# A change to a kernel

A Trainium2 kernel in raw Bass. Each change is traced through the code before it is run; then its result is given, and at the end why.

## The inputs

The reference program's inputs, by name, type and shape:

~~~text
x: float32 [64, 64, 256]
cond_512: float32 [64, 128]
itok_BxS_0_999: int32 [64, 64]
itok_BxS_0_4: int32 [64, 64]
cond_64: float32 [64, 64]
fside_Bx32_0: float32 [64, 32]
mask_BxS_ik0: int32 [64, 64]
L0_cond_down_project: float32 [256, 64]
L0_cond_down_gamma: float32 [128, 64]
L0_cond_down_beta: float32 [128, 64]
L0_cond_up_project: float32 [64, 256]
L0_cond_up_gamma: float32 [128, 256]
L0_cond_up_beta: float32 [128, 256]
L1_cond_W_dec: float32 [128, 7710]
L1_cond_b_dec: float32 [7710]
L1_cond_V: float32 [30, 256]
L2_cond_k_aff_w: float32 [256, 128]
L2_cond_k_aff_b: float32 [256]
L2_cond_k_w: float32 [256, 256]
L2_cond_k_b: float32 [256]
L2_cond_o_aff_w: float32 [256, 128]
L2_cond_o_aff_b: float32 [256]
L2_cond_o_w: float32 [256, 256]
L2_cond_o_b: float32 [256]
L3_cond_pw_g: float32 [250, 256]
L3_cond_pw_b: float32 [250, 256]
L3_cond_cp_g: float32 [5, 256]
L3_cond_cp_b: float32 [5, 256]
L3_cond_tm_g: float32 [5, 256]
L3_cond_tm_b: float32 [5, 256]
L3_cond_ms_g: float32 [3, 256]
L3_cond_ms_b: float32 [3, 256]
L3_cond_mem_W1: float32 [128, 256]
L3_cond_mem_b1: float32 [256]
L3_cond_mem_W2: float32 [256, 256]
L3_cond_mem_b2: float32 [256]
L3_cond_mem_g: float32 [256]
L3_cond_mem_be: float32 [256]
L3_cond_noi_W1: float32 [64, 256]
L3_cond_noi_b1: float32 [256]
L3_cond_noi_W2: float32 [256, 256]
L3_cond_noi_b2: float32 [256]
L3_cond_noi_g: float32 [256]
L3_cond_noi_be: float32 [256]
L3_cond_res_W1: float32 [32, 256]
L3_cond_res_b1: float32 [256]
L3_cond_res_W2: float32 [256, 256]
L3_cond_res_b2: float32 [256]
L3_cond_res_g: float32 [256]
L3_cond_res_be: float32 [256]
L3_cond_int_W1: float32 [1536, 256]
L3_cond_int_b1: float32 [256]
L3_cond_int_W2: float32 [256, 256]
L3_cond_int_b2: float32 [256]
L3_cond_int_g: float32 [256]
L3_cond_int_be: float32 [256]
L3_cond_aw: float32 [6]
~~~

## The kernel

This version passes the check below. Parts that the changes do not touch are left out, as marked.

~~~python
from contextlib import ExitStack
import concourse.bass as bass
from concourse import mybir
F32 = mybir.dt.float32
BF16 = mybir.dt.bfloat16
I32 = mybir.dt.int32
ALU = mybir.AluOpType
ACT = mybir.ActivationFunctionType
AX = mybir.AxisListType
B, S, D = 64, 64, 256
CB = 8
N = CB * S
NC = B // CB
NT = N // 128
NH, HD = 16, 16
H0 = 64
K1 = 30
NP = 3
TERMS = ((0, 0), (0, 1), (1, 0), (1, 1), (0, 2), (2, 0))
LN_EPS = 1e-5
DEMOD_EPS = 1e-8
SCALE = HD ** -0.5
QG = 16
MLPS = ("mem", "noi", "res")
def build(nc, t, out):
    ctx = ExitStack()
    with ctx:
        def sb(name, shape, dt=F32):
            return ctx.enter_context(nc.sbuf_tensor(name, shape, dt))
        def sem(name):
            return ctx.enter_context(nc.semaphore(name))
        ident = sb("ident", [128, 128])
        batch_eye = sb("batch_eye", [128, B])
        rowclass = sb("rowclass", [128, 1])
        neghalf = sb("neghalf", [128, 128])
        ones3 = sb("ones3", [3, 128], BF16)
        w_down = sb("w_down", [128, 2, 128])
        w_up = sb("w_up", [H0, D + H0])
# ... lines 39 to 43 left out
        v1 = sb("v1", [K1, D])
        kwT = sb("kwT", [128, 2, D])
        owT = sb("owT", [128, 2, D])
        style = sb("style", [128, 2, 2, B])
        demod = sb("demod", [128, 2, 2, B])
        cols = sb("cols", [128, 14])
        w1 = sb("w1", [128, 12, D])
        w2 = sb("w2", [128, 2, D])
        tables = sb("tables", [24, 4 * D], BF16)
        b2_parts = sb("b2_parts", [3, D], BF16)
        last_gb = sb("last_gb", [128, 2, D])
        vec_rows = sb("vec_rows", [B, D])
        pw_idx = sb("pw_idx", [128, NC * NT], I32)
        pw_now = sb("pw_now", [128, NT], I32)
        bd = sb("bd", [128, 128, NP, S], BF16)
        bd_f32 = bd[:, :, :, :].rearrange("p a c b -> p (a c b)").bitcast(F32)
        w_dec = bd_f32[:, 0:K1 * (D + 1)].rearrange("p (k i) -> p k i", k=K1)
        xin = sb("xin", [128, NT, D])
        xT = sb("xT", [128, 2, N])
# ... lines 63 to 66 left out
        x0 = sb("x0", [128, 2, N])
        u_chunk = sb("u_chunk", [128, 2, CB, 32])
        u1 = sb("u1", [K1, N])
        ys = sb("ys", [128, 2, N])
        x1 = sb("x1", [128, 2, N])
        kx = sb("kx", [128, 2, N])
# ... lines 73 to 76 left out
        ex = sb("ex", [128, NH, S])
        ep = sb("ep", [128, NH, NP, S], BF16)
        rz = sb("rz", [128, 4, QG])
        av = sb("av", [128, HD, S])
        attnT = sb("attnT", [128, 2, N])
        tT = sb("tT", [128, 2, N])
        tmp_o, th = tT, tT
        x1r = sb("x1r", [128, 2, N])
        x2T = sb("x2T", [128, 2, N])
        x2k = sb("x2k", [128, NT, D])
        stats = sb("stats", [128, 3, NT, 6])
        mv = sb("mv", [128, 3, NT, 2])
        ve = sb("ve", [128, 3, NT])
        rstd = sb("rstd", [128, 3, NT])
        xn = sb("xn", [128, NT, D])
        h1 = sb("h1", [128, NT, D])
        pwgb = sb("pwgb", [128, NT, 2 * D])
        xnT = sb("xnT", [128, 2, N])
        hnT = sb("hnT", [128, 2, N])
        idx_rows = sb("idx_rows", [24, N], I32)
        onehot = sb("onehot", [24, N], BF16)
# ... lines 98 to 107 stand in the diff
        dgam = xnT[:, 0, 192:256]
        dbet = xnT[:, 0, 256:320]
        bdec = xnT[:, 1, 0:60].rearrange("p (a k) -> p a k", a=2)
        bdec_last = xnT[0:K1, 1, 64:65]
        aw = xnT[:, 1, 72:78]
        awx = xnT[:, 1, 80:96]
        tabT = xnT[:, 1, 96:122].rearrange("p (a r) -> p a r", a=2)
        style2 = xnT[:, 1, 128:384].rearrange("p (l a b) -> p l a b", l=2, a=2)
        ugam = hnT[:, 0, 0:D]
# ... lines 117 to 140 stand in the diff
        P01, P23 = pp[:, 0:1024], pp[:, 1024:2048]
        P2, P3 = pp[:, 1024:1536], pp[:, 1536:2048]
        kx_dram = nc.dram_tensor("kx_dram", [CB, HD, NH, NP * S], BF16, kind="Internal").ap()
        av_dram = nc.dram_tensor("av_dram", [CB, NH, HD, S], F32, kind="Internal").ap()
# ... lines 145 to 160 stand in the diff
        d_td = sem("keys_loaded"); d_bdk = sem("key_blocks_loaded"); d_v = sem("values_loaded")
        d_exw = sem("exp_stored"); d_bde = sem("exp_blocks_loaded"); d_ow = sem("av_stored"); d_or = sem("attnT_loaded")
        d_idx = sem("indices_loaded"); d_pw = [sem(f"pw_gathered{i}") for i in range(NT)]; d_out = sem("out_stored")
        p_xT = sem("p_xT"); p_down = sem("p_down"); p_db = sem("p_db"); p_up = sem("p_up"); p_ub = sem("p_ub")
# ... lines 165 to 183 left out
        def after(eng, s, c, n=1):
            if isinstance(c, int) and c < 0:
                return
            eng.wait_ge(s, (c + 1) * n)
# ... lines 188 to 195 left out
        def by_batch2(ap):
# ... lines 197 to 205 stand in the diff
            step(NC - 1, NC - 2, NC - 3)
# ... lines 207 to 248 stand in the diff
                    sp.dma_start(u_chunk[:, :, :, :].rearrange("p i b k -> p i (b k)"),
                                 u_dram[:, :, bass.ds(a * CB * 32, CB * 32)]).then_inc(d_u, 16)
# ... lines 251 to 288 left out
                if a is not None:
# ... lines 290 to 295 stand in the diff
                                     td[r, :, :, :].rearrange("p h c s -> p h (c s)")).then_inc(d_bdk, 16)
# ... lines 297 to 308 left out
                if a is not None:
# ... lines 310 to 316 stand in the diff
            sp.wait_ge(d_ow, 16 * NC)
            sp.wait_ge(d_exw, 16 * NC)
        @block.gpsimd
        def _(gp):
# ... lines 321 to 324 left out
            gp.memset(vt[:, HD:HD + 1, 0:1, :], 1.0).then_inc(s_const, 1)
            gp.memset(vt[:, HD:HD + 1, 1:NP, :], 0.0).then_inc(s_const, 1)
            gp.memset(src5[:, 2 * D:3 * D], 0.0).then_inc(s_const, 1)
            gp.memset(src3[:, 0:2 * D], 0.0).then_inc(s_const, 1)
# ... lines 329 to 344 stand in the diff
                gp.tensor_scalar(ve[:, i, :], mv[:, i, :, 1], LN_EPS, None, ALU.add).then_inc(g_ve[i], 1)
# ... lines 346 to 351 stand in the diff
                                     per_batch2(style[:, 1, :, :], d), ALU.mult).then_inc(g_ao, 1)
                    after(gp, d_idx, d, 32)
                    after(gp, p_hid, d - 1)
# ... lines 355 to 360 stand in the diff
                    gp.tensor_tensor(x2k[:, :, :], x2k[:, :, :],
# ... lines 362 to 367 stand in the diff
                    gp.tensor_copy(pw_now[:, :], pw_idx[:, bass.ds(b * NT, NT)]).then_inc(g_pw, 1)
# ... lines 369 to 374 left out
                if d is not None:
                    rsqrt(2, d)
                    after(gp, v_yg, d)
                    after(gp, g_x2b, d)
# ... lines 379 to 385 stand in the diff
            pe.wait_ge(s_load, LOADED)
            pe.wait_ge(s_const, 12)
# ... lines 388 to 391 left out
            for l in range(2):
                for a in range(2):
                    q = 256 + 64 * (2 * l + a)
                    mm(ph[:, q:q + 64], affT[:, l, 128 * a:128 * a + 128], condT, start=True, stop=True)
# ... lines 396 to 452 stand in the diff
                        ins = mm(dst[:, 512 * o:512 * o + 512], w[:, k, 128 * o:128 * o + 128], x[:, k, :],
                                 start=(k == 0), stop=(k == 1))
                ins.then_inc(s, 1)
# ... lines 456 to 479 left out
            def values(q, b):
# ... lines 481 to 486 left out
                for g in range(QG):
                    o = 512 * (q % 2) + (HD + 1) * g
                    for n, (p, r) in enumerate(TERMS):
                        ins = mm(pk[:, o:o + HD + 1], bd[:, :, p, QG * q + g], vt[:, :, r, QG * q + g],
                                 start=(n == 0), stop=(n == len(TERMS) - 1))
                ins.then_inc(p_av, 1)
            def step(a, b, d):
                if a is not None:
# ... lines 495 to 505 stand in the diff
                    after(pe, v_av, b - 1, 4)
# ... lines 507 to 513 left out
                if a is not None:
                    after(pe, a_act0, a)
                    for o in range(2):
# ... lines 517 to 522 stand in the diff
                    after(pe, v_row_mid, a)
                    after(pe, v_t2, a)
                    for o in range(2):
# ... lines 526 to 534 stand in the diff
                    after(pe, d_u, a, 16)
                    for q in range(CB):
                        for k in range(2):
                            ins = mm(P2[0:32, S * q:S * q + S], u_chunk[:, k, q, :], x0[:, k, S * q:S * q + S],
                                     start=(k == 0), stop=(k == 1))
                    ins.then_inc(p_u, 1)
                if d is not None:
# ... lines 542 to 544 left out
                    for j in range(NT):
                        for f in range(2):
# ... lines 547 to 552 stand in the diff
                        q = 3 * D + 128 * o
                        mm(ph[:, 512 * o:512 * o + 512], tables[:, q:q + 128], onehot[:, :], start=True, stop=False,
# ... lines 555 to 604 left out
                if d is not None:
                    after(pe, v_hid, d)
                    for j in range(NT):
                        o = ph[:, D * j:D * j + D]
                        for k in range(2):
# ... lines 610 to 631 stand in the diff
                    fn(xT[:, :, :], halves(P01), ACT.Copy).then_inc(a_xT, 1)
                    after(act, v_t2, a)
                    fn(act0, t1, ACT.Relu).then_inc(a_act0, 1)
# ... lines 635 to 658 left out
                if d is not None:
                    after(act, p_hnT, d)
                    after(act, p_hid, d - 1)
                    fn(hnT[:, :, :], halves(P23), ACT.Copy).then_inc(a_hnT, 1)
                    after(act, p_hid, d)
# ... lines 664 to 670 stand in the diff
            seq = [0]
            def ordered(ins):
                seq[0] += 1
# ... lines 674 to 687 stand in the diff
            cp(ug[:, :, :], ph[:, 128:256].rearrange("p (a b) -> p a b", a=2))
            for l in range(2):
                for a in range(2):
                    q = 256 + 64 * (2 * l + a)
                    ts(style[:, l, a, :], ph[:, q:q + 64], cols[:, 4 * l + a:4 * l + a + 1], None, ALU.add)
# ... lines 693 to 758 stand in the diff
                after(ve_, v_bn[i], c, NT)
                settled(ve_)
                for j in range(NT):
                    ve_.bn_aggr(mv[:, i, j, :], stats[:, i, j, :]).then_inc(v_mv[i], 1)
# ... lines 763 to 768 left out
            def quotients(q, b):
# ... lines 770 to 773 left out
                ve_.reciprocal(rz[:, q, :], pkq[:, HD, :]).then_inc(v_rz, 1)
                ve_.wait_ge(v_rz, 4 * b + q + 1)
                tt(av[:, :, QG * q:QG * q + QG], pkq[:, 0:HD, :],
# ... lines 777 to 782 stand in the diff
                       per_batch(batch_eye[64:128, :], 64, a), ALU.mult).then_inc(v_row_in, 1)
                    tt(by_batch(t1), by_batch(P2[0:H0, :]), per_batch(dg[:, :], H0, a), ALU.mult
                       ).then_inc(v_t1, 1)
# ... lines 786 to 791 stand in the diff
                    tt(by_batch2(x0[:, :, :]), by_batch2(halves(P01)), per_batch2(ug[:, :, :], a), ALU.mult
# ... lines 793 to 795 left out
                if b is not None:
# ... lines 797 to 799 left out
                    after(ve_, v_max, b)
# ... lines 801 to 806 stand in the diff
                if b is not None:
                    after(ve_, a_ep0, b)
# ... lines 809 to 814 stand in the diff
                    after(ve_, d_x1r, d, 16)
# ... lines 816 to 818 left out
                if b is not None:
# ... lines 820 to 825 stand in the diff
# ... lines 826 to 835 left out
                if d is not None:
# ... lines 837 to 843 left out
                    tt(h1[:, :, :], h1[:, :, :], pwgb[:, :, D:2 * D], ALU.add).then_inc(v_h1, 1)
                    after(ve_, v_h1, d)
                    moments(1, h1, d)
# ... lines 847 to 852 stand in the diff
# ... lines 853 to 883 left out
                if d is not None:
# ... lines 885 to 888 left out
# ... lines 889 to 895 stand in the diff
# ... lines 896 to 902 left out
    w_dec = g["L1_cond_W_dec"].reshape(128, D + 1, K1)
    b_dec = g["L1_cond_b_dec"].reshape(D + 1, K1)
    rowclass = np.zeros((128, 1), f)
# ... lines 906 to 910 left out
        "batch_eye": np.tile(np.eye(B, dtype=f), (2, 1)),
# ... lines 912 to 940 left out
~~~

## The check

Each version is built for the chip and then run in the instruction-level simulator with its race detector on. The run must end, and the outputs must be finite and agree with the reference within bounds. A version can fail by a data race, a semaphore race, a deadlock, NaN or inf, wrong values, a read of memory that it has not written, or a refusal by the build. The simulator fills memory that was never written with NaN and refuses most reads of bytes that still belong to an earlier tile. The race detector takes semaphore waits and drains, with what follows from them, as order. Queue order serves between TensorE's matmuls and transposes, except in the row-tile case below; on another engine it does not order a compute instruction's write after an earlier compute instruction's read, whatever the distance. It also counts as data races, when nothing orders them, two engines on one PSUM bank and 32-partition quadrant, reads included; two matmuls from different row tiles of one tiling mode into one bank and quadrant; and two Pool instructions in which different Q7 cores both read or both write the same 16 partitions, the cores being counted from each operand's start partition. A wait on an engine's compute instruction covers its earlier compute instructions. Most reads of SBUF or PSUM bytes last written under another tensor's name are refused, padding included.

## Change 1, to the kernel above

~~~diff
--- before.py
+++ after.py
@@ -98,10 +98,10 @@
         ind = sb("ind", [B, N])
         hid = sb("hid", [128, 2, N])
         yn = h1
-        ex_flat = ex[:, :, :].rearrange("p a b -> p (a b)")
-        av_flat = av[:, :, :].rearrange("p a b -> p (a b)")
-        u_pieces = [xT, x0, x1, ys]
-        u_piece = [u[:, :, :].rearrange("p a n -> p (a n)").rearrange("p (b k) -> p b k", k=32) for u in u_pieces]
+        def flat(ap):
+            return ap.rearrange("p a b -> p (a b)")
+        u_pieces = [flat(u[:, :, :]) for u in (kx, av, ex, attnT)]
+        u_piece = [u.rearrange("p (b k) -> p b k", k=32) for u in u_pieces]
         condT = xnT[:, 0, 0:B]
         c64T = xnT[0:64, 0, 64:64 + B]
         fsT = xnT[0:32, 0, 128:128 + B]
@@ -117,24 +117,25 @@
         ubet = hnT[:, 0, D:2 * D]
         affT = hnT[:, 1, :].rearrange("p (l i) -> p l i", l=2)
         mw1 = {"mem": hid[:, 0, 0:D], "noi": hid[0:64, 0, D:2 * D], "res": hid[0:32, 1, 0:D]}
+        ep_f32 = ep[:, :, :, :].rearrange("p a b c -> p (a b c)").bitcast(F32)
         mw2 = {"mem": tmp_o[:, 0, :].rearrange("p (k j) -> p k j", k=2),
                "noi": tmp_o[:, 1, :].rearrange("p (k j) -> p k j", k=2),
-               "res": x2T[:, 0, :].rearrange("p (k j) -> p k j", k=2)}
+               "res": ep_f32[:, 0:2 * D].rearrange("p (k j) -> p k j", k=2)}
         sq = x1r[:, :, :].rearrange("p l (k o) -> p l k o", k=2)
-        rows = pwgb[0:B, :, :].rearrange("p a b -> p (a b)")[:, 0:6 * D].rearrange("p (r j) -> p r j", r=6)
-        rows2 = attnT[0:B, :, :].rearrange("p a b -> p (a b)").rearrange("p (r j) -> p r j", r=4)
-        mx = ex_flat[:, 0:384].rearrange("p (m a b) -> p m a b", m=3, a=2)
-        mth = ex_flat[:, 384:768].rearrange("p (m a b) -> p m a b", m=3, a=2)
+        rows = flat(pwgb[0:B, :, :])[:, 0:6 * D].rearrange("p (r j) -> p r j", r=6)
+        rows2 = h1[0:B, :, :]
+        mx = flat(ex[:, :, :])[:, 0:384].rearrange("p (m a b) -> p m a b", m=3, a=2)
+        mth = flat(ex[:, :, :])[:, 384:768].rearrange("p (m a b) -> p m a b", m=3, a=2)
         mvec = xn[0:B, 0:3, :]
-        mvT = av_flat[:, 0:384].rearrange("p (m a b) -> p m a b", m=3, a=2)
-        src5 = ep[0:5, :, :, :].rearrange("p a b c -> p (a b c)").bitcast(F32)[:, 0:4 * D]
-        src3 = x2k[0:3, :, :].rearrange("p a b -> p (a b)")
-        parts5 = h1[0:5, :, :].rearrange("p a b -> p (a b)").bitcast(BF16)[:, 0:2048].rearrange("p (s c) -> p s c", s=2)
-        parts5l = av_flat[0:5, 384:896].bitcast(BF16)
-        parts3 = kx[0:3, :, :].rearrange("p a b -> p (a b)").bitcast(BF16).rearrange("p (s c) -> p s c", s=2)
+        mvT = flat(x1r[:, :, :])[:, 0:384].rearrange("p (m a b) -> p m a b", m=3, a=2)
+        src5 = flat(x2T[0:5, :, :])
+        src3 = flat(x2k[0:3, :, :])
+        parts5 = flat(hid[0:5, :, :]).bitcast(BF16).rearrange("p (s c) -> p s c", s=2)
+        parts5l = tT[0:5, 0, :].bitcast(BF16)
+        parts3 = flat(hnT[0:3, :, :]).bitcast(BF16).rearrange("p (s c) -> p s c", s=2)
         parts3l = ind[0:3, :].bitcast(BF16)
-        b2src = idx_rows[0:1, 0:D].bitcast(F32)
-        b2p = x2T[0:1, 1, 0:3 * D // 2].bitcast(BF16).rearrange("p (s c) -> p s c", s=3)
+        b2src = x2k[32:33, 0, :]
+        b2p = flat(x2k[32:33, :, :])[:, D:D + 3 * D // 2].bitcast(BF16).rearrange("p (s c) -> p s c", s=3)
         pp = ctx.enter_context(nc.psum_tensor("pp", [128, 4 * 512], F32))
         ph = ctx.enter_context(nc.psum_tensor("ph", [128, 1024], F32))
         pk = ctx.enter_context(nc.psum_tensor("pk", [128, 1024], F32))
@@ -145,16 +146,17 @@
         ex_dram = nc.dram_tensor("ex_dram", [CB, NH, NH, NP * S], BF16, kind="Internal").ap()
         u_dram = nc.dram_tensor("u_dram", [128, 2, B * 32], F32, kind="Internal").ap()
         x1_dram = nc.dram_tensor("x1_dram", [128, NC, 2 * N], F32, kind="Internal").ap()
-        s_load = sem("setup_loaded"); s_wdec = sem("w_dec_loaded"); s_const = sem("constants_set")
-        s_tab = sem("tables_moved"); s_zero = sem("bd_zeroed"); s_ready = sem("setup_done")
+        s_load = sem("first_loads"); s_late = sem("late_loads"); s_wdec = sem("w_dec_loaded")
+        s_const = sem("constants_set"); s_tab = sem("tables_moved"); s_zero = sem("bd_zeroed")
         s_settled = sem("settled")
-        ps_par = sem("ps_params"); ps_u0 = sem("ps_u_half0"); ps_u1 = sem("ps_u_half1"); ps_mh = sem("ps_mlp_hidden")
+        ps_par = sem("ps_params"); ps_u = sem("ps_u_parts"); ps_mh = sem("ps_mlp_hidden")
         ps_ss = sem("ps_demod_sums"); ps_h2 = sem("ps_mlp_out"); ps_vT = sem("ps_mlp_out_T"); ps_vec = sem("ps_vec")
         ps_tb = sem("ps_table_shifts")
         vs_par = sem("vs_params"); vs_sq = sem("vs_squares"); vs_ss = sem("vs_demod_sums"); vs_aw = sem("vs_aw")
-        vs_w1 = sem("vs_w1_scaled"); vs_mlp = sem("vs_mlp_hidden"); vs_u = sem("vs_u"); d_usave = sem("u_saved"); d_u = sem("u_chunk_loaded"); vs_mv = sem("vs_mlp_variance")
+        vs_w1 = sem("vs_w1_scaled"); vs_mlp = sem("vs_mlp_hidden"); vs_u = sem("vs_u"); d_usave = sem("u_saved")
+        d_u = sem("u_chunk_loaded"); vs_mv = sem("vs_mlp_variance")
         vs_vec = sem("vs_mlp_out"); vs_vT = sem("vs_mlp_out_T"); vs_row = sem("vs_vec_rows")
-        vs_parts = sem("vs_parts"); vs_seq = sem("vs_seq")
+        vs_parts = sem("vs_parts"); vs_seq = sem("vs_seq"); vs_last = sem("vs_setup_done")
         as_aw = sem("as_aw_exp"); as_mx = sem("as_mlp_pre"); as_mth = sem("as_mlp_tanh")
         gs_dem = sem("gs_demod"); gs_rs = sem("gs_mlp_rstd"); g_pw = sem("g_pw_now")
         d_x = sem("x_loaded"); d_x1w = sem("x1_stored"); d_x1r = sem("x1_back"); d_kxw = sem("kx_stored")
@@ -197,9 +199,15 @@
             return ap.rearrange("p a (b s) -> p a b s", s=S)
         def halves(ap):
             return ap.rearrange("p (a n) -> p a n", a=2)
-        def stages(step, eng):
+        def first(c):
+            return isinstance(c, int) and c == 0
+        def stages(step, eng, networks=None, small_tables=None):
             step(0, None, None)
+            if networks:
+                networks()
             step(1, 0, None)
+            if small_tables:
+                small_tables()
             step(2, 1, 0)
             with eng.Fori(3, NC - 1) as i:
                 step(i, i - 1, i - 2)
@@ -207,42 +215,47 @@
             step(None, NC - 1, NC - 2)
             step(None, None, NC - 1)
         block = ctx.enter_context(nc.Block())
-        setup_loads = (
-            (condT, t["condT"]), (c64T, t["c64T"]), (fsT, t["fsT"]),
-            (dgam, t["dgam"]), (dbet, t["dbet"]), (ugam, t["ugam"]), (ubet, t["ubet"]),
+        first_loads = (
+            (condT, t["condT"]), (dgam, t["dgam"]), (dbet, t["dbet"]), (ugam, t["ugam"]), (ubet, t["ubet"]),
             (affT[:, 0, :], t["kaffT"]), (affT[:, 1, :], t["oaffT"]), (cols[:, :], t["cols"]),
-            (bdec, t["bdec"]), (bdec_last, t["bdec_last"]), (v1[:, :], t["V"]),
-            (ident[:, :], t["ident"]),
-            (batch_eye[:, :], t["batch_eye"]), (rowclass[:, :], t["rowclass"]),
-            (w_down[:, :, 0:H0], t["down"]), (w_up[:, 0:D], t["up"]),
-            (kwT[:, :, :], t["kwT"]), (owT[:, :, :], t["owT"]),
+            (bdec_last, t["bdec_last"]), (ident[:, :], t["ident"]), (batch_eye[:, :], t["batch_eye"]),
+            (w_down[:, :, 0:H0], t["down"]), (bdec, t["bdec"]),
+            (w_up[:, 0:D], t["up"]), (kwT[:, :, :], t["kwT"]), (owT[:, :, :], t["owT"]), (v1[:, :], t["V"]))
+        late_loads = (
+            (c64T, t["c64T"]), (fsT, t["fsT"]), (aw, t["aw"].broadcast_to([128, 6])),
             (mw1["mem"], t["mem_W1"]), (mw1["noi"], t["noi_W1"]), (mw1["res"], t["res_W1"]),
-            (aw, t["aw"].broadcast_to([128, 6])), (tabT, t["tabT"]),
             (mw2["mem"], t["mem_W2"]), (mw2["noi"], t["noi_W2"]), (mw2["res"], t["res_W2"]),
             (rows, t["rows"][0:1, 0:6, :].broadcast_to([B, 6, D])),
             (rows2, t["rows"][0:1, 6:10, :].broadcast_to([B, 4, D])),
-            (w1[:, :, :], t["w1"]), (w2[:, :, :], t["w2"]),
-            (last_gb[:, :, :], t["last_gb"].broadcast_to([128, 2, D])),
+            (w1[:, :, :], t["w1"]), (w2[:, :, :], t["w2"]), (tabT, t["tabT"]),
             (src5[:, 0:D], t["cp_g"]), (src5[:, D:2 * D], t["tm_g"]), (src3[:, 2 * D:3 * D], t["ms_g"]),
-            (b2src, t["b2"]), (pw_idx[:, :], t["pw_idx"]))
-        LOADED = 16 * len(setup_loads)
+            (b2src, t["b2"]), (pw_idx[:, :], t["pw_idx"]), (rowclass[:, :], t["rowclass"]),
+            (last_gb[:, :, :], t["last_gb"].broadcast_to([128, 2, D])))
+        LOADED, LATE = 16 * len(first_loads), 16 * len(late_loads)
         @block.sync
         def _(sp):
+            for dst, src in first_loads[:9]:
+                sp.dma_start(dst, src).then_inc(s_load, 16)
             sp.dma_start(w_dec, t["w_dec"]).then_inc(s_wdec, 16)
-            for dst, src in setup_loads:
+            for dst, src in first_loads[9:]:
                 sp.dma_start(dst, src).then_inc(s_load, 16)
             sp.dma_start(xin[:, :, :], t["x"][:, 0:NT, :]).then_inc(d_x, 16)
-            sp.wait_ge(vs_parts, 1)
-            for s in range(3):
-                sp.dma_start(tables[5 * s:5 * s + 5, :], parts5[:, s, :] if s < 2 else parts5l).then_inc(s_tab, 16)
-                sp.dma_start(tables[15 + 3 * s:18 + 3 * s, :], parts3[:, s, :] if s < 2 else parts3l).then_inc(s_tab, 16)
-                sp.dma_start(b2_parts[s:s + 1, :], b2p[:, s, :]).then_inc(s_tab, 16)
+            for dst, src in late_loads:
+                sp.dma_start(dst, src).then_inc(s_late, 16)
+            sp.wait_ge(s_const, 12)
             for i in range(4):
-                sp.wait_ge(vs_u, i + 1)
-                sp.wait_ge(s_const, 12)
-                sp.dma_start(u_dram[:, i // 2, 1024 * (i % 2):1024 * (i % 2) + 1024], u_pieces[i][:, :, :].rearrange("p a n -> p (a n)")).then_inc(d_usave, 16)
-            sp.wait_ge(s_ready, 1)
-            sp.wait_ge(s_zero, 1)
+                sp.wait_ge(vs_u, 4 * (i // 2) + 4)
+                sp.dma_start(u_dram[:, i // 2, 1024 * (i % 2):1024 * (i % 2) + 1024], u_pieces[i]
+                             ).then_inc(d_usave, 16)
+            sp.wait_ge(d_usave, 64)
+            def small_tables():
+                sp.wait_ge(vs_parts, 1)
+                for s in range(3):
+                    sp.dma_start(tables[5 * s:5 * s + 5, :], parts5[:, s, :] if s < 2 else parts5l
+                                 ).then_inc(s_tab, 16)
+                    sp.dma_start(tables[15 + 3 * s:18 + 3 * s, :], parts3[:, s, :] if s < 2 else parts3l
+                                 ).then_inc(s_tab, 16)
+                    sp.dma_start(b2_parts[s:s + 1, :], b2p[:, s, :]).then_inc(s_tab, 16)
             def step(a, b, d):
                 if a is not None:
                     after(sp, p_u, a - 1)
@@ -290,6 +303,8 @@
                     after(sp, d_td, a, 16)
                     settled(sp)
                     after(sp, p_av, a - 1, 4)
+                    if first(a):
+                        sp.wait_ge(s_zero, 1)
                     for q in range(CB):
                         r = slice(16 * q, 16 * q + 16)
                         sp.dma_start(bd[r, r, :, :].rearrange("p h c s -> p h (c s)"),
@@ -310,7 +325,7 @@
                     for q in range(CB):
                         sp.dma_start(vt[16 * q:16 * q + 16, 0:HD, :, :].rearrange("p d c s -> p d (c s)"),
                                      kx_dram[q].rearrange("d h s -> h d s")).then_inc(d_v, 16)
-            stages(step, sp)
+            stages(step, sp, small_tables=small_tables)
             sp.wait_ge(d_out, 16 * NC)
             sp.wait_ge(d_x1w, 16 * NC)
             sp.wait_ge(d_kxw, 32 * NC)
@@ -329,16 +344,9 @@
             for i in range(4):
                 gp.memset(u_piece[i][:, :, K1:32], 0.0).then_inc(s_const, 1)
             gp.wait_ge(s_const, 12)
-            gp.wait_ge(vs_ss, 1)
-            dm = demod[:, :, :, :].rearrange("p l a b -> p (l a b)")
-            for l in range(2):
-                q = dm[:, 128 * l:128 * l + 128]
-                gp.tensor_tensor(q, q, neghalf[:, :], ALU.pow).then_inc(gs_dem, 1)
-            gp.wait_ge(vs_mv, 1)
-            gp.tensor_tensor(rstd[0:B, 0, 0:3], ve[0:B, 0, 0:3], neghalf[0:B, 0:3], ALU.pow).then_inc(gs_rs, 1)
-            gp.wait_ge(ps_u1, 1)
-            gp.memset(bd_f32, 0.0).then_inc(s_zero, 1)
-            gp.wait_ge(s_ready, 1)
+            def networks():
+                gp.wait_ge(vs_mv, 1)
+                gp.tensor_tensor(rstd[0:B, 0, 0:3], ve[0:B, 0, 0:3], neghalf[0:B, 0:3], ALU.pow).then_inc(gs_rs, 1)
             def rsqrt(i, c):
                 after(gp, v_mv[i], c, NT)
                 settled(gp)
@@ -346,6 +354,15 @@
                 after(gp, g_ve[i], c)
                 gp.tensor_tensor(rstd[:, i, :], ve[:, i, :], neghalf[:, 0:NT], ALU.pow).then_inc(g_rs[i], 1)
             def step(a, b, d):
+                if a is not None:
+                    if first(a):
+                        gp.wait_ge(vs_ss, 1)
+                    q = demod[:, :, :, bass.ds(a * CB, CB)]
+                    gp.tensor_tensor(q, q, neghalf[:, 0:4 * CB].rearrange("p (l a b) -> p l a b", l=2, a=2), ALU.pow
+                                     ).then_inc(gs_dem, 1)
+                    if first(a):
+                        gp.wait_ge(ps_u, 4)
+                        gp.memset(bd_f32, 0.0).then_inc(s_zero, 1)
                 if d is not None:
                     after(gp, d_or, d, 32)
                     gp.tensor_tensor(by_batch2(attnT[:, :, :]), by_batch2(attnT[:, :, :]),
@@ -355,6 +372,8 @@
                     settled(gp)
                     gp.tensor_scalar(onehot[:, :], idx_rows[:, :], rowclass[0:24, :], None, ALU.is_equal
                                      ).then_inc(g_oh, 1)
+                    if first(d):
+                        gp.wait_ge(s_tab, 9 * 16)
                     gp.tensor_copy(by_batch(ind[:, :]), per_batch(batch_eye[0:B, :], B, d)).then_inc(g_ind, 1)
                     rsqrt(0, d)
                     after(gp, v_xn, d, NT)
@@ -362,6 +381,10 @@
                                      last_gb[:, 1:2, :].to_broadcast([128, NT, D]), ALU.add).then_inc(g_x2b, 1)
                     rsqrt(1, d)
                 if b is not None:
+                    if first(b):
+                        gp.wait_ge(vs_mv, 1)
+                        gp.wait_ge(vs_vec, 1)
+                        gp.wait_ge(s_late, LATE)
                     after(gp, v_h1, b - 1)
                     for j in range(NT):
                         after(gp, d_pw[j], b - 1, 16)
@@ -379,7 +402,7 @@
                     gp.tensor_tensor(yn[:, :, :], yn[:, :, :], x2k[:, :, :], ALU.add).then_inc(g_y, 1)
                     after(gp, g_y, d)
                     gp.dma_start(out[:, bass.ds(d * NT, NT), :], yn[:, :, :]).then_inc(d_out, 16)
-            stages(step, gp)
+            stages(step, gp, networks=networks)
         @block.tensor
         def _(pe):
             mm, tr = pe.matmul, pe.transpose
@@ -396,57 +419,62 @@
             mm(ph[64:128, 576:832], condT, ubet, start=True, stop=True)
             pe.wait_ge(s_wdec, 16)
             mm(ph[0:K1, 512:576], w_dec[:, :, D], condT, start=True, stop=True).then_inc(ps_par, 1)
-            for m, (name, s) in enumerate(zip(MLPS, (condT, c64T, fsT))):
-                for a in range(2):
-                    q = 64 * (2 * m + a)
-                    x = mm(pk[:, q:q + 64], mw1[name][:, 128 * a:128 * a + 128], s, start=True, stop=True)
-            x.then_inc(ps_mh, 1)
-            for k in range(K1):
-                x = mm(pp[:, 64 * k:64 * k + 64], w_dec[:, k, 0:128], condT, start=True, stop=True)
-            x.then_inc(ps_u0, 1)
-            pe.wait_ge(vs_sq, 1)
-            for l in range(2):
-                for a in range(2):
-                    q = 512 + 64 * (2 * l + a)
+            def first_factor(i):
+                bank, ks = (pk, range(0, 16)) if i % 2 == 0 else (ph, range(16, K1))
+                if i == 1:
+                    pe.wait_ge(vs_par, 1)
+                if i >= 2:
+                    pe.wait_ge(vs_u, 2 * i - 2)
+                for n, k in enumerate(ks):
+                    ins = mm(bank[:, 64 * n:64 * n + 64], w_dec[:, k, 128 * (i // 2):128 * (i // 2) + 128], condT,
+                             start=True, stop=True)
+                ins.then_inc(ps_u, 1)
+            def demod_sums():
+                pe.wait_ge(vs_sq, 2)
+                pe.wait_ge(vs_u, 6)
+                for l in range(2):
+                    for a in range(2):
+                        q = 64 * (2 * l + a)
+                        for k in range(2):
+                            ins = mm(pk[:, q:q + 64], sq[:, l, k, 128 * a:128 * a + 128], style2[:, l, k, :],
+                                     start=(k == 0), stop=(k == 1))
+                ins.then_inc(ps_ss, 1)
+            def networks():
+                pe.wait_ge(s_late, LATE)
+                pe.wait_ge(vs_ss, 1)
+                for m, (name, s) in enumerate(zip(MLPS, (condT, c64T, fsT))):
+                    for a in range(2):
+                        q = 64 * (2 * m + a)
+                        ins = mm(pk[:, q:q + 64], mw1[name][:, 128 * a:128 * a + 128], s, start=True, stop=True)
+                ins.then_inc(ps_mh, 1)
+                pe.wait_ge(vs_mlp, 1)
+                pe.wait_ge(vs_u, 8)
+                for m, name in enumerate(MLPS):
                     for k in range(2):
-                        x = mm(pk[:, q:q + 64], sq[:, l, k, 128 * a:128 * a + 128], style2[:, l, k, :],
-                               start=(k == 0), stop=(k == 1))
-            x.then_inc(ps_ss, 1)
-            pe.wait_ge(vs_mlp, 1)
-            pe.wait_ge(vs_par, 1)
-            for m, name in enumerate(MLPS):
+                        ins = mm(ph[0:B, 256 * m:256 * m + 256], mx[:, m, k, :], mw2[name][:, k, :],
+                                 start=(k == 0), stop=(k == 1))
+                ins.then_inc(ps_h2, 1)
+                pe.wait_ge(vs_vec, 1)
+                for m in range(3):
+                    for a in range(2):
+                        q = 64 * (2 * m + a)
+                        ins = tr(ph[:, q:q + 64], mvec[:, m, 128 * a:128 * a + 128], ident[0:B, 0:B])
+                ins.then_inc(ps_vT, 1)
+            def small_tables():
+                pe.wait_ge(vs_vT, 1)
+                pe.wait_ge(vs_w1, 1)
+                for n, (lo, hi, blk) in enumerate(((0, 5, 0), (5, 10, 2))):
+                    for k in range(2):
+                        mm(ph[0:5, 0:D], tabT[:, k, lo:hi], w1[:, blk + k, :],
+                           start=(n == 0 and k == 0), stop=(n == 1 and k == 1))
                 for k in range(2):
-                    x = mm(ph[0:B, 256 * m:256 * m + 256], mx[:, m, k, :], mw2[name][:, k, :],
-                           start=(k == 0), stop=(k == 1))
-            x.then_inc(ps_h2, 1)
-            pe.wait_ge(vs_vec, 1)
-            for m in range(3):
-                for a in range(2):
-                    q = 64 * (2 * m + a)
-                    x = tr(pk[:, q:q + 64], mvec[:, m, 128 * a:128 * a + 128], ident[0:B, 0:B])
-            x.then_inc(ps_vT, 1)
-            pe.wait_ge(vs_w1, 1)
-            for n, (lo, hi, blk) in enumerate(((0, 5, 0), (5, 10, 2))):
-                for k in range(2):
-                    mm(ph[0:5, 0:D], tabT[:, k, lo:hi], w1[:, blk + k, :],
-                       start=(n == 0 and k == 0), stop=(n == 1 and k == 1))
-            for k in range(2):
-                x = mm(ph[0:3, 512:512 + D], tabT[:, k, 10:13], w1[:, 10 + k, :], start=(k == 0), stop=(k == 1))
-            x.then_inc(ps_tb, 1)
-            pe.wait_ge(vs_vT, 1)
-            pe.wait_ge(vs_ss, 1)
-            for m in range(3):
-                for k in range(2):
-                    x = mm(pk[0:B, 512:768], mvT[:, m, k, :], w1[:, 4 + 2 * m + k, :],
-                           start=(m == 0 and k == 0), stop=(m == 2 and k == 1))
-            x.then_inc(ps_vec, 1)
-            pe.wait_ge(vs_row, 1)
-            pe.wait_ge(vs_parts, 1)
-            for k in range(K1):
-                o = pk[:, 64 * k:64 * k + 64] if k < 16 else ph[:, 64 * (k - 16):64 * (k - 16) + 64]
-                x = mm(o, w_dec[:, k, 128:256], condT, start=True, stop=True)
-            x.then_inc(ps_u1, 1)
-            pe.wait_ge(s_ready, 1)
+                    ins = mm(ph[0:3, D:2 * D], tabT[:, k, 10:13], w1[:, 10 + k, :], start=(k == 0), stop=(k == 1))
+                ins.then_inc(ps_tb, 1)
+                for m in range(3):
+                    for k in range(2):
+                        ins = mm(ph[0:B, 512:768], mvT[:, m, k, :], w1[:, 4 + 2 * m + k, :],
+                                 start=(m == 0 and k == 0), stop=(m == 2 and k == 1))
+                ins.then_inc(ps_vec, 1)
             def proj(dst, w, x, s):
                 for o in range(2):
                     for k in range(2):
@@ -495,11 +523,15 @@
                     after(pe, d_x, a, 16)
                     after(pe, v_hT, a - 3)
                     turn(P01, xin, p_xT)
+                    if first(a):
+                        first_factor(0)
                     after(pe, a_xT, a)
                     after(pe, a_hnT, a - 3)
                     for k in range(2):
                         ins = mm(P2, w_down[:, k, :], xT[:, k, :], start=(k == 0), stop=(k == 1))
                     ins.then_inc(p_down, 1)
+                    if first(a):
+                        first_factor(1)
                 if b is not None:
                     after(pe, d_td, b, 16)
                     after(pe, d_bdk, b, 128)
@@ -517,6 +549,8 @@
                         mm(P01[:, 512 * o:512 * o + 512], w_up[:, 128 * o:128 * o + 128], act0,
                            start=True, stop=True)
                     mm(P2[64:128, :], w_up[:, D:D + H0], act0, start=True, stop=True).then_inc(p_up, 1)
+                    if first(a):
+                        first_factor(2)
                 if b is not None:
                     scores(40, S, b)
                 if a is not None:
@@ -526,9 +560,14 @@
                         ins = mm(P23[:, 512 * o:512 * o + 512], ub_rows[64:128, 128 * o:128 * o + 128], row_mid,
                                  start=True, stop=True)
                     ins.then_inc(p_ub, 1)
+                    if first(a):
+                        first_factor(3)
+                        demod_sums()
                 if d is not None:
                     after(pe, g_ao, d)
                     after(pe, v_yn, d - 1, NT)
+                    if first(d):
+                        pe.wait_ge(vs_row, 1)
                     proj(ph, owT, attnT, p_o)
                 if a is not None:
                     after(pe, v_x0, a)
@@ -547,6 +586,9 @@
                             q = D * j + 128 * f
                             ins = tr(P01[:, q:q + 128], x2T[:, f, 128 * j:128 * j + 128], ident[:, :])
                     ins.then_inc(p_x2k, 1)
+                    if first(d):
+                        pe.wait_ge(s_tab, 9 * 16)
+                        pe.wait_ge(vs_last, 1)
                     after(pe, g_ind, d)
                     after(pe, g_oh, d)
                     for o in range(2):
@@ -610,22 +652,21 @@
                             mm(o, hid[:, k, 128 * j:128 * j + 128], w2[:, k, :], start=(k == 0), stop=False)
                         ins = mm(o, ones3[:, :], b2_parts[:, :], start=False, stop=True)
                     ins.then_inc(p_y, 1)
-            stages(step, pe)
+            stages(step, pe, networks, small_tables)
         @block.scalar
         def _(act):
             fn = act.activation
-            act.wait_ge(vs_aw, 2)
-            fn(awx[:, 0:6], aw, ACT.Exp).then_inc(as_aw, 1)
-            act.wait_ge(s_load, LOADED)
-            act.wait_ge(ps_mh, 1)
-            for m in range(3):
-                for a in range(2):
-                    q = 64 * (2 * m + a)
-                    fn(mx[:, m, a, :], pk[:, q:q + 64], ACT.Identity, bias=cols[:, 8 + 2 * m + a:9 + 2 * m + a]
-                       ).then_inc(as_mx, 1)
-            act.wait_ge(as_mx, 6)
-            fn(mth, mx, ACT.Tanh, scale=0.5).then_inc(as_mth, 1)
-            act.wait_ge(s_ready, 1)
+            def networks():
+                act.wait_ge(vs_aw, 2)
+                fn(awx[:, 0:6], aw, ACT.Exp).then_inc(as_aw, 1)
+                act.wait_ge(ps_mh, 1)
+                for m in range(3):
+                    for a in range(2):
+                        q = 64 * (2 * m + a)
+                        fn(mx[:, m, a, :], pk[:, q:q + 64], ACT.Identity, bias=cols[:, 8 + 2 * m + a:9 + 2 * m + a]
+                           ).then_inc(as_mx, 1)
+                act.wait_ge(as_mx, 6)
+                fn(mth, mx, ACT.Tanh, scale=0.5).then_inc(as_mth, 1)
             def step(a, b, d):
                 if a is not None:
                     after(act, p_xT, a)
@@ -664,7 +705,7 @@
                     after(act, p_y, d - 1)
                     fn(th[:, :, :], halves(ph[:, :]), ACT.Tanh, scale=0.5).then_inc(a_th, 1)
                     fn(hid[:, :, :], halves(ph[:, :]), ACT.Copy).then_inc(a_hid, 1)
-            stages(step, act)
+            stages(step, act, networks)
         @block.vector
         def _(ve_):
             tt, ts, stt, cp = ve_.tensor_tensor, ve_.tensor_scalar, ve_.scalar_tensor_tensor, ve_.tensor_copy
@@ -674,14 +715,8 @@
                 ins.then_inc(vs_seq, 1)
                 ve_.wait_ge(vs_seq, seq[0])
             ve_.wait_ge(s_load, LOADED)
-            ordered(ve_.tensor_reduce(awx[:, 8:9], aw, AX.X, ALU.max))
-            ts(aw, aw, awx[:, 8:9], None, ALU.subtract).then_inc(vs_aw, 2)
             tt(sq[:, 0, :, :], kwT[:, :, :], kwT[:, :, :], ALU.mult)
-            ordered(tt(sq[:, 1, :, :], owT[:, :, :], owT[:, :, :], ALU.mult))
-            ve_.wait_ge(as_aw, 1)
-            ordered(ve_.reduce_sum(awx[:, 9:10], awx[:, 0:6], AX.X))
-            ordered(ve_.reciprocal(awx[:, 10:11], awx[:, 9:10]))
-            ordered(ts(awx[:, 0:6], awx[:, 0:6], awx[:, 10:11], None, ALU.mult))
+            tt(sq[:, 1, :, :], owT[:, :, :], owT[:, :, :], ALU.mult).then_inc(vs_sq, 1)
             ve_.wait_ge(ps_par, 1)
             cp(dg[:, :], ph[0:H0, 0:64])
             cp(db_rows[64:128, :], ph[64:128, 64:128])
@@ -693,66 +728,66 @@
             cp(ub_rows[64:128, :], ph[64:128, 576:832])
             ts(u_last[:, :], ph[0:K1, 512:576], bdec_last, None, ALU.add).then_inc(vs_par, 1)
             ve_.wait_ge(vs_par, 1)
-            ordered(tt(style2, style[:, :, :, :], style[:, :, :, :], ALU.mult))
-            ve_.nop().then_inc(vs_sq, 1)
-            ve_.wait_ge(as_mth, 1)
-            ordered(stt(mx, mth, 1.0, mx, ALU.add, ALU.mult))
-            ts(mx, mx, 0.5, None, ALU.mult).then_inc(vs_mlp, 1)
-            ve_.wait_ge(ps_u0, 1)
-            bd0, bd1 = bdec[:, 0, :].unsqueeze(1), bdec[:, 1, :].unsqueeze(1)
-            for i in range(2):
-                r = slice(32 * i, 32 * i + 32)
-                tt(u_piece[i][:, :, 0:K1], pp[:, 0:64 * K1].rearrange("p (k b) -> p b k", b=B)[:, r, :],
-                   bd0.to_broadcast([128, 32, K1]), ALU.add).then_inc(vs_u, 1)
-            ve_.wait_ge(ps_ss, 1)
-            ts(demod[:, :, :, :], pk[:, 512:768].rearrange("p (l a b) -> p l a b", l=2, a=2), DEMOD_EPS, None,
-               ALU.add).then_inc(vs_ss, 1)
-            ve_.wait_ge(ps_h2, 1)
-            ordered(tt(mvec, ph[0:B, 0:768].rearrange("p (m j) -> p m j", m=3), rows[:, 0:3, :], ALU.add))
-            for m in range(3):
-                ordered(ve_.bn_stats(stats[0:B, 0, m, :], mvec[:, m, :]))
-                ordered(ve_.bn_aggr(mv[0:B, 0, m, :], stats[0:B, 0, m, :]))
-            ts(ve[0:B, 0, 0:3], mv[0:B, 0, 0:3, 1], LN_EPS, None, ALU.add).then_inc(vs_mv, 1)
-            for m in range(6):
-                ts(w1[:, 2 * m:2 * m + 2, :], w1[:, 2 * m:2 * m + 2, :], awx[:, m:m + 1], None, ALU.mult)
-            ordered(ts(w2[:, :, :], w2[:, :, :], 0.5, None, ALU.mult))
-            ve_.nop().then_inc(vs_w1, 1)
-            ve_.wait_ge(gs_rs, 1)
-            for m in range(3):
-                ordered(ts(mvec[:, m, :], mvec[:, m, :], mv[0:B, 0, m, 0:1], rstd[0:B, 0, m:m + 1],
-                           ALU.subtract, ALU.mult))
-            ordered(tt(mvec, mvec, rows[:, 3:6, :], ALU.mult))
-            tt(mvec, mvec, rows2[:, 0:3, :], ALU.add).then_inc(vs_vec, 1)
-            ve_.wait_ge(ps_vT, 1)
-            cp(mvT, pk[:, 0:384].rearrange("p (m a b) -> p m a b", m=3, a=2)).then_inc(vs_vT, 1)
-            ve_.wait_ge(ps_tb, 1)
-            cp(src5[:, 3 * D:4 * D], ph[0:5, 0:D])
-            ordered(cp(src3[:, 3 * D:4 * D], ph[0:3, 512:512 + D]))
-            for src, dst in ((src5, (parts5[:, 0, :], parts5[:, 1, :], parts5l)),
-                             (src3, (parts3[:, 0, :], parts3[:, 1, :], parts3l)),
-                             (b2src, (b2p[:, 0, :], b2p[:, 1, :], b2p[:, 2, :]))):
+            tt(style2, style[:, :, :, :], style[:, :, :, :], ALU.mult).then_inc(vs_sq, 1)
+            def first_factor(i):
+                bank, k0, k1 = (pk, 0, 16) if i % 2 == 0 else (ph, 16, K1)
+                ve_.wait_ge(ps_u, i + 1)
+                src = bank[:, 0:64 * (k1 - k0)].rearrange("p (k b) -> p b k", b=B)
+                for j in range(2):
+                    tt(u_piece[2 * (i // 2) + j][:, :, k0:k1], src[:, 32 * j:32 * j + 32, :],
+                       bdec[:, i // 2, k0:k1].unsqueeze(1).to_broadcast([128, 32, k1 - k0]), ALU.add
+                       ).then_inc(vs_u, 1)
+            def demod_sums():
+                ve_.wait_ge(ps_ss, 1)
+                ts(demod[:, :, :, :], pk[:, 0:256].rearrange("p (l a b) -> p l a b", l=2, a=2), DEMOD_EPS, None,
+                   ALU.add).then_inc(vs_ss, 1)
+            def networks():
+                ve_.wait_ge(s_late, LATE)
+                ordered(ve_.tensor_reduce(awx[:, 8:9], aw, AX.X, ALU.max))
+                ts(aw, aw, awx[:, 8:9], None, ALU.subtract).then_inc(vs_aw, 2)
+                ve_.wait_ge(as_aw, 1)
+                ordered(ve_.reduce_sum(awx[:, 9:10], awx[:, 0:6], AX.X))
+                ordered(ve_.reciprocal(awx[:, 10:11], awx[:, 9:10]))
+                ordered(ts(awx[:, 0:6], awx[:, 0:6], awx[:, 10:11], None, ALU.mult))
+                ve_.wait_ge(as_mth, 1)
+                ordered(stt(mx, mth, 1.0, mx, ALU.add, ALU.mult))
+                ts(mx, mx, 0.5, None, ALU.mult).then_inc(vs_mlp, 1)
+                for m in range(6):
+                    ts(w1[:, 2 * m:2 * m + 2, :], w1[:, 2 * m:2 * m + 2, :], awx[:, m:m + 1], None, ALU.mult)
+                ts(w2[:, :, :], w2[:, :, :], 0.5, None, ALU.mult).then_inc(vs_w1, 1)
+                ve_.wait_ge(ps_h2, 1)
+                ordered(tt(mvec, ph[0:B, 0:768].rearrange("p (m j) -> p m j", m=3), rows[:, 0:3, :], ALU.add))
+                for m in range(3):
+                    ordered(ve_.bn_stats(stats[0:B, 0, m, :], mvec[:, m, :]))
+                for m in range(3):
+                    ordered(ve_.bn_aggr(mv[0:B, 0, m, :], stats[0:B, 0, m, :]))
+                ts(ve[0:B, 0, 0:3], mv[0:B, 0, 0:3, 1], LN_EPS, None, ALU.add).then_inc(vs_mv, 1)
+                ve_.wait_ge(gs_rs, 1)
+                for m in range(3):
+                    ordered(ts(mvec[:, m, :], mvec[:, m, :], mv[0:B, 0, m, 0:1], rstd[0:B, 0, m:m + 1],
+                               ALU.subtract, ALU.mult))
+                ordered(tt(mvec, mvec, rows[:, 3:6, :], ALU.mult))
+                tt(mvec, mvec, rows2[:, 0:3, :], ALU.add).then_inc(vs_vec, 1)
+                ve_.wait_ge(ps_vT, 1)
+                cp(mvT, ph[:, 0:384].rearrange("p (m a b) -> p m a b", m=3, a=2)).then_inc(vs_vT, 1)
+            def small_tables():
+                ve_.wait_ge(ps_vec, 1)
+                tt(vec_rows[:, :], ph[0:B, 512:768], rows2[:, 3, :], ALU.add)
+                cp(src5[:, 3 * D:4 * D], ph[0:5, 0:D])
+                cp(src3[:, 3 * D:4 * D], ph[0:3, D:2 * D]).then_inc(vs_row, 1)
+                ve_.wait_ge(vs_row, 1)
+                work = ((src5, (parts5[:, 0, :], parts5[:, 1, :], parts5l)),
+                        (src3, (parts3[:, 0, :], parts3[:, 1, :], parts3l)),
+                        (b2src, (b2p[:, 0, :], b2p[:, 1, :], b2p[:, 2, :])))
                 for s in range(3):
-                    ordered(cp(dst[s], src))
-                    if s < 2:
-                        ordered(tt(src, src, dst[s], ALU.subtract))
-            ve_.nop().then_inc(vs_parts, 1)
-            ve_.wait_ge(ps_vec, 1)
-            tt(vec_rows[:, :], pk[0:B, 512:768], rows2[:, 3, :], ALU.add).then_inc(vs_row, 1)
-            ordered(tt(w1[:, 4:6, :], w1[:, 4:6, :], w1[:, 6:8, :], ALU.add))
-            ordered(tt(w1[:, 4:6, :], w1[:, 4:6, :], w1[:, 8:10, :], ALU.add))
-            ve_.wait_ge(ps_u1, 1)
-            for i in range(2):
-                r = slice(32 * i, 32 * i + 32)
-                tt(u_piece[2 + i][:, :, 0:16], pk[:, :].rearrange("p (k b) -> p b k", b=B)[:, r, :],
-                   bd1[:, :, 0:16].to_broadcast([128, 32, 16]), ALU.add).then_inc(vs_seq, 1)
-                seq[0] += 1
-                tt(u_piece[2 + i][:, :, 16:K1], ph[:, 0:64 * (K1 - 16)].rearrange("p (k b) -> p b k", b=B)[:, r, :],
-                   bd1[:, :, 16:K1].to_broadcast([128, 32, K1 - 16]), ALU.add).then_inc(vs_u, 1)
-            ve_.wait_ge(d_usave, 64)
-            ve_.wait_ge(s_tab, 9 * 16)
-            ve_.wait_ge(gs_dem, 2)
-            ve_.nop().then_inc(s_ready, 1)
-            ve_.wait_ge(s_ready, 1)
+                    for src, dst in work:
+                        ordered(cp(dst[s], src))
+                    for src, dst in work:
+                        if s < 2:
+                            ordered(tt(src, src, dst[s], ALU.subtract))
+                ve_.nop().then_inc(vs_parts, 1)
+                ordered(tt(w1[:, 4:6, :], w1[:, 4:6, :], w1[:, 6:8, :], ALU.add))
+                tt(w1[:, 4:6, :], w1[:, 4:6, :], w1[:, 8:10, :], ALU.add).then_inc(vs_last, 1)
             def moments(i, src, c):
                 for j in range(NT):
                     ve_.bn_stats(stats[:, i, j, :], src[:, j, :]).then_inc(v_bn[i], 1)
@@ -777,6 +812,8 @@
                    rz[:, q:q + 1, :].to_broadcast([128, HD, QG]), ALU.mult).then_inc(v_av, 1)
             def step(a, b, d):
                 if a is not None:
+                    if first(a):
+                        first_factor(0)
                     after(ve_, p_down, a)
                     after(ve_, a_act0, a - 1)
                     tt(by_batch(row_in), by_batch(P2[64:128, :]),
@@ -786,6 +823,8 @@
                     after(ve_, p_db, a)
                     after(ve_, v_t1, a)
                     tt(t1, t1, P3[0:H0, :], ALU.add).then_inc(v_t2, 1)
+                    if first(a):
+                        first_factor(1)
                     after(ve_, p_up, a)
                     tt(by_batch(row_mid), by_batch(P2[64:128, :]), per_batch(batch_eye[64:128, :], B, a), ALU.mult
                        ).then_inc(v_row_mid, 1)
@@ -801,6 +840,8 @@
                     tt(ex[:, :, :].rearrange("p h s -> p s h"), pk[:, :].rearrange("p (s h) -> p s h", h=NH),
                        rowmax[:, :].unsqueeze(2).to_broadcast([128, S, NH]), ALU.subtract).then_inc(v_dif, 1)
                 if a is not None:
+                    if first(a):
+                        first_factor(2)
                     after(ve_, p_ub, a)
                     after(ve_, v_x0a, a)
                     tt(x0[:, :, :], x0[:, :, :], halves(P23), ALU.add).then_inc(v_x0, 1)
@@ -809,6 +850,8 @@
                     tt(ex[:, :, :], ex[:, :, :], ep[:, :, 0, :], ALU.subtract).then_inc(v_er, 1)
                 if d is not None:
                     after(ve_, p_o, d)
+                    if first(d):
+                        ve_.wait_ge(s_tab, 9 * 16)
                     tt(by_batch2(tmp_o[:, :, :]), by_batch2(halves(ph[:, :])), per_batch2(demod[:, 1, :, :], d),
                        ALU.mult).then_inc(v_o, 1)
                     after(ve_, v_o, d)
@@ -820,6 +863,9 @@
                     after(ve_, a_ep1, b)
                     tt(ep[:, :, 2, :], ex[:, :, :], ep[:, :, 1, :], ALU.subtract).then_inc(v_ep, 1)
                 if a is not None:
+                    if first(a):
+                        first_factor(3)
+                        demod_sums()
                     after(ve_, p_u, a)
                     tt(by_batch(u1[:, :]), by_batch(P2[0:K1, :]), per_batch(u_last[:, :], K1, a), ALU.add
                        ).then_inc(v_u1, 1)
@@ -847,6 +893,9 @@
                 if a is not None:
                     after(ve_, p_kx, a)
                     after(ve_, v_kp, a - 1)
+                    after(ve_, gs_dem, a)
+                    if first(a):
+                        ve_.wait_ge(d_usave, 64)
                     tt(by_batch2(kx[:, :, :]), by_batch2(halves(P23)), per_batch2(demod[:, 0, :, :], a), ALU.mult
                        ).then_inc(v_kx, 1)
                 if b is not None:
@@ -889,7 +938,7 @@
                     after(ve_, v_yn, d, NT)
                     tt(yn[:, :, :], yn[:, :, :], last_gb[:, 0:1, :].to_broadcast([128, NT, D]), ALU.mult
                        ).then_inc(v_yg, 1)
-            stages(step, ve_)
+            stages(step, ve_, networks, small_tables)
 def kernel(**inputs):
     import numpy as np
     import concourse.bacc as bacc
~~~

### Trace

1. Hunks in order.
- Aliases: the u pieces move to kx, av, ex, attnT. mw2["res"] goes to ep, rows2 to h1, mvT to x1r, src5 to x2T, parts5 to hid, parts5l to tT, parts3 to hnT, and b2src and b2p to x2k partition 32.
- Semaphores: s_late, ps_u and vs_last added; s_ready, ps_u0 and ps_u1 gone.
- `stages` gains networks after step 0 and small_tables after step 1.
- Loads are split 15 first, the rest late.
- sp: u stores before the stages, table moves later, s_zero before bd.
- gp: demod pow per chunk, bd memset in step 0, extra waits at the first b and d.
- PE, ACT, DVE: setup is cut into first_factor(0..3), demod_sums, networks, small_tables.

2. Shapes. kx and attnT are 2*512, av is 16*64 and ex 16*64, each 1024 fp32 = 32 batches * 32. hid as bf16 is 2048 = 2*1024. tT[0:5,0] gives 1024 bf16, and ind gives 1024. b2p takes 384 fp32 = 768 bf16 = 3*256, inside x2k's 1024 from 256. ep holds 1536 fp32 against 512 used. No tensor is added. The demod slice [128,2,2,8] matches `neghalf[:, 0:4 * CB]`, 32 wide.

3. Load counts. `first_loads[:9]` plus `[9:]` gives all 15, so 240 is reachable. w_dec has its own semaphore, which PE waits on. s_late is compared only with its full total. ACT lost its s_load wait and reads cols as a bias; in networks it first waits `act.wait_ge(vs_aw, 2)`, raised by DVE after both totals. gp reads batch_eye after vs_ss, which follows DVE's s_load wait, and rowclass and pw_idx after its own s_late wait at b=0. The cols read in networks is closed by vs_aw.

4. Can step 0 deadlock? PE: turn, first_factor(0) raises ps_u to 1; p_down; first_factor(1) needs vs_par, done in setup; ps_u 2. DVE: first_factor(0) gives vs_u 2, then t2, then first_factor(1) gives 4. PE after p_up: first_factor(2) needs vs_u 2; ps_u 3. DVE finishes x0a, takes ps_u 3, vs_u 6, then waits p_ub. PE sends p_ub without needing vs_u 6, then first_factor(3) needs vs_u 4, and demod_sums needs 6 and vs_sq 2. DVE: v_x0, then ps_u 4, vs_u 8, ps_ss, vs_ss. sp stores at 4 and 8, waits d_usave 64, loads u_chunk; PE's d_u wait then clears. DVE waits p_u only after vs_u 8. gp: vs_ss, pow, ps_u 4, memset; DVE's kx wait on gs_dem is met. No cycle appears.

5. PSUM in step 0 and networks. pk: factor 0 is read by DVE before factor 2 (vs_u 2); factor 2 before the demod sums (vs_u 6); demod before the MLP hidden (vs_ss); ACT's read of pk before scores, through as_mx, mth, vs_mlp, which PE waits on. ph: the parameters before factor 1 (vs_par); factor 1 before factor 3 (vs_u 4); factor 3 before h2 (vs_u 8); h2 before the transposes (vs_vec); transposes before the tables (vs_vT); tables before the first proj (vs_row). The rule that two engines may not share a bank and quadrant, as the Trainium skill's PSUM page states, is met at each handover.

6. Accumulation in ph bank 0 in small_tables: ph[0:5,0:256] takes four matmuls, start only on the first; then ph[0:3,256:512] starts. The later start clears bits, not data, over the bank, and the first group is complete by then. The vector row sits in bank 1. Row tiles of the setup matmuls all start at partition 0 (K=128, 64, 32), so no two tiles of one mode meet there.

7. Is ex overwritten while its store runs? ex is u piece 2, stored after vs_u 8. ACT writes mx into ex in networks without naming d_usave. DVE waits `ve_.wait_ge(d_usave, 64)` before kx in step 0, and only later raises vs_aw, which ACT waits on. Pad memsets come before the stores by sp's s_const wait. kx itself has the same DVE wait; av is written later on DVE; attnT is loaded by sp after its own wait of 64. Ordered.

8. The other borrowed buffers.
- x1r: sq is read by PE until ps_ss, which DVE waits on before mvT. mvT is read until ps_vec, which precedes vs_parts; sp takes that before step(2,1,0).
- ep: mw2["res"] is read until ps_h2; DVE waits on that in networks before v_dif of b=0. ACT's line between v_dif and ep is not printed, though DVE's a_ep0 and a_ep1 waits surround it.
- pwgb: rows is last read by the mult before vs_vec; gp waits vs_vec before its first gather.
- h1: rows2[:,3] is read before vs_row, which DVE waits on.
- hid, hnT, tT, x2k, ind: the part copies are read by DMA until s_tab 144. DVE waits 144 before tmp_o, gp before ind, PE before the table matmuls. hnT and hid writes by ACT follow PE work beyond that wait; x2k and x2T follow tmp_o.

9. Does DVE read src5 and src3 before gp's memsets of them? DVE never names s_const there, but it waited gs_rs, issued by gp after its own wait for 12. src5[:,3D:] and src3[:,3D:] are copied before vs_row, waited on before the splitting. Each split op is `ordered`, so copy, subtract, copy run in sequence. x2k[32:33] operands share one quadrant.

10. WAR on Pool: networks reads ve and writes rstd; rsqrt(0,0) writes both later. gp waits vs_mv and vs_vec at b=0, and vs_vec follows gs_rs. Demod chunks are disjoint bytes, all starting at partition 0. gs_dem counts a+1: 1, 2, 3, through the loop 3..6, then 8 at a=7. The pow opens gp's step, before any d wait, and gp's step a-1 ends on DVE's v_yg of step a-1, so there is no cycle in a middle trip.

11. bd: w_dec is last read at ps_u 4; gp memsets then; sp waits s_zero before the first block write. PE's scores wait d_bdk. Loads of bdec, condT and tabT in xnT are read before PE and DVE reach d=0 (PE waited vs_w1, vs_u 8), so ACT's later xnT write is ordered.

12. networks and small_tables across engines: PE s_late, ps_mh; ACT mx, mth; DVE vs_mlp, w1 scaling; PE h2; DVE vs_mv; gp gs_rs; DVE vs_vec; PE ps_vT; DVE vs_vT. Later DVE's in-place w1 sums follow ps_vec, and PE waits vs_last before using them. vs_seq is raised only by `ordered`, so seq matches.

13. Weighing: no fault is found in printed lines. The riskiest new access is ACT's mx write into ex during the u stores, closed by `ve_.wait_ge(d_usave, 64)` ahead of vs_aw. The remaining doubt lies in omitted lines that might touch a borrowed buffer early. The forecast is a pass.

Verdict before the run: it passes the check (chance of passing: 82 in 100).

### Result

The version passed the check.

## Why change 1 passed

A near version failed with a data race:

~~~text
RaceCondition: Single-core race (core 0)
WRITE(ind) without proper synchronization with prior op WRITE(ind) which is Pool instruction #30, but this WRITE is only synchronized with Pool instructions through #21.
Prior Instruction I-512 :  PL TensorCopy out=[dt.float32@ind_set:[[512, 64], [1, 512]]] in=[dt.float32@batch_eye_set:[[64, 64], [1, 8], [0, 64]]]  update:S[g_ind]++1
Current Instruction I-5846 : DVE TensorCopy wait:S[vs_seq]>=29 out=[dt.bfloat16@ind_set:[[1024, 3], [1, 1024]]] in=[dt.float32@x2k_set:[[1024, 3], [1, 1024]]]  update:S[vs_seq]++1
~~~

From that version to this one:

~~~diff
--- before.py
+++ after.py
@@ -373,4 +373,6 @@
                     gp.tensor_scalar(onehot[:, :], idx_rows[:, :], rowclass[0:24, :], None, ALU.is_equal
                                      ).then_inc(g_oh, 1)
+                    if first(d):
+                        gp.wait_ge(s_tab, 9 * 16)
                     gp.tensor_copy(by_batch(ind[:, :]), per_batch(batch_eye[0:B, :], B, d)).then_inc(g_ind, 1)
                     rsqrt(0, d)
@@ -849,4 +851,6 @@
                 if d is not None:
                     after(ve_, p_o, d)
+                    if first(d):
+                        ve_.wait_ge(s_tab, 9 * 16)
                     tt(by_batch2(tmp_o[:, :, :]), by_batch2(halves(ph[:, :])), per_batch2(demod[:, 1, :, :], d),
                        ALU.mult).then_inc(v_o, 1)
~~~

The tight place is buffer sharing. `parts3l = ind[0:3, :].bitcast(BF16)` makes Pool's selector tile `ind` the scratch for the third part of `src3`. `small_tables` now runs between steps, while Pool may already be in its first `d` step. DVE writes those bytes through `ordered(cp(dst[s], src))`, then a DMA reads them into `tables`. Pool writes all of `ind` from `batch_eye`.

The near version lacks Pool's `gp.wait_ge(s_tab, 9 * 16)`. Its message names both writes: I-512, Pool's TensorCopy from `batch_eye`, and I-5846, DVE's TensorCopy of three bf16 rows from `x2k`, the tile under `src3`. DVE is ordered with Pool only through #21, not #30.

In this version the order runs `vs_parts`, then sp's nine table DMAs, then `s_tab` at 144, then Pool's copy. A DMA's data has landed only at its full increment of 16, as the Trainium skill's DMA page states, so 144 also covers the reads. In the kernel before the change, every step waited for `s_ready`, raised after `s_tab` 144.

DVE's added wait guards a different tile: `parts5l` lies in `tT`, which is also `tmp_o`. The message does not show that pair; not run. The deciding rule, that semaphore waits and drains order accesses on different engines and program position does not, comes from the check; the message shows the missing order.

On a chip. No chip run of this version is shown, and a pass in the simulator leaves that open.

The trace in hindsight. The forecast was right. Step 8 decided it: the part copies "are read by DMA until s_tab 144", with "gp before ind" and "DVE waits 144 before tmp_o". That is the line the near version lacked, although step 13 ranked `mx` in `ex` as riskier.

Step 1 is false in "15 first", and step 3 in "gives all 15, so 240 is reachable": `first_loads` has 17 entries, 9 and 8, so `LOADED` is 272. The total is still reached.

Step 8 leaned on left-out lines for ACT's `ep` write and for the later writes to `x2k`, `x2T`, `hid` and `hnT`. The pass settles those doubts for the simulator only.

To carry over. When setup work is moved between pipeline steps and a global ready gate is removed, list each borrowed buffer's next writer on every engine, and find the wait on the last scratch use, DMA reads included, that this writer makes itself or follows through another engine's semaphore.
